# Perceiver layer: cross-attention, causal self-attention and quantised gated FFN

A Trainium2 kernel in Tile, and a series of changes to it. Each change is traced through the code, then its result is given.

The main loop takes 64 batch items in eight groups: for each item PE forms cross-attention scores and products, ScalarE takes exponentials and copies PSUM out, and DVE and Pool do maxima, normalisation and residual work. Between these parts `fill()` slips in steps of two streams, self-attention of the previous group and the quantised feed-forward of the group before that. A step may put its DVE work on the list `later` through `leave`; it is emitted when `clock` reaches its due tick, or when `run(k)` flushes its own stream. `tc.manual_schedule` keeps PE, ScalarE, DVE and Pool in emission order, so the place at which deferred work is emitted decides when a tile's slot comes free. The tags counted below are `mm` with four PSUM slots, `h` and `xn` with two slots each, and `hq` with one.

## The inputs

The reference program's inputs, by name, type and shape:

~~~text
x: float32 [64, 64, 256]
ctx_1024: float32 [64, 256, 256]
L0_xattn_Wq: float32 [256, 256]
L0_xattn_bq: float32 [256]
L0_xattn_Wk: float32 [256, 256]
L0_xattn_bk: float32 [256]
L0_xattn_Wv: float32 [256, 256]
L0_xattn_bv: float32 [256]
L0_xattn_Wo: float32 [256, 256]
L0_xattn_bo: float32 [256]
L0_attn_w_qkv: float32 [256, 768]
L0_attn_b_qkv: float32 [768]
L0_attn_w_out: float32 [256, 256]
L0_attn_b_out: float32 [256]
L0_ffn_w_gate: float32 [1024, 256]
L0_ffn_w_up: float32 [1024, 256]
L0_ffn_w_down: float32 [256, 1024]
~~~

## The kernel

This version passes the check below.

~~~python
from contextlib import ExitStack
import concourse.bass as bass
import concourse.tile as tile
from concourse import mybir
from concourse._compat import with_exitstack
F32 = mybir.dt.float32
BF16 = mybir.dt.bfloat16
AF = mybir.ActivationFunctionType
ALU = mybir.AluOpType
AX = mybir.AxisListType
PSUM = bass.MemoryType.PSUM
P = 128
D = 256
H = 16
E = D // H
KC = D // P
NJ = P // (2 * E)
B = 64
T = 64
S = 256
SC = S // P
G = 8
NG = B // G
NT = G * T
NI = NT // P
FF = 1024
FC = FF // P
MAGIC = 12582912.0
NEG = -3.0e38
EPS = 1e-5
@with_exitstack
def tile_perceiver(ctx: ExitStack, tc: tile.TileContext, a: dict, out: bass.AP):
    nc = tc.nc
    order = ctx.enter_context(ExitStack())
    const = ctx.enter_context(tc.tile_pool(name="const", bufs=1))
    io = ctx.enter_context(tc.tile_pool(name="io", bufs=3))
    act = ctx.enter_context(tc.tile_pool(name="act", bufs=2))
    att = ctx.enter_context(tc.tile_pool(name="att", bufs=2))
    small = ctx.enter_context(tc.tile_pool(name="small", bufs=4))
    ps_sc = ctx.enter_context(tc.tile_pool(name="ps_sc", bufs=1, space=PSUM))
    ps_mm = ctx.enter_context(tc.tile_pool(name="ps_mm", bufs=4, space=PSUM))
    def mm_tile(name, dtype=F32):
        return ps_mm.tile([P, 512 if dtype == F32 else 1024], dtype, tag="mm", name=name)
    def constant(name, dtype=F32, eng=None):
        src = a[name]
        t = const.tile(list(src.shape), dtype, name=name)
        (eng or nc.scalar).dma_start(t, src)
        return t
    def load_x(g):
        t = io.tile([P, NI, D], F32, tag="x", name=f"x_{g}", bufs=4)
        nc.sync.dma_start(t, a["x"][g])
        return t
    def load_ctx(bp):
        t = io.tile([P, KC, 2 * S], F32, tag="cT", name=f"cT_{bp}", bufs=2)
        nc.sync.dma_start(t, a["ctx"][bp])
        return t
    cTs = {0: load_ctx(0)}
    wT = {n: constant("w" + n, eng=nc.sync) for n in "kv"}
    bkc = constant("bk_c")
    xs = {0: load_x(0)}
    ident = constant("ident")
    wT["q"] = constant("wq", eng=nc.sync)
    par = constant("par")
    qpar = constant("qpar")
    bqc, bqkc = constant("bq_c"), constant("bqk_c")
    bqc, bqkc = constant("bq_c"), constant("bqk_c")
    sel = constant("sel", BF16)
    cTs[1] = load_ctx(1)
    wT["o"] = constant("wo", eng=nc.sync)
    causal = constant("causal")
    bvc, bv2c = constant("bv_c"), constant("bv2_c")
    brow = att.tile([P, 2, D], F32, tag="PT", name="brow")
    for i, name in enumerate(("bo_r", "bo2_r")):
        nc.scalar.dma_start(brow[:, i, :], a[name])
    xs[1] = load_x(1)
    wqkv = constant("wqkv", eng=nc.sync)
    wout = constant("wout", eng=nc.sync)
    ident16 = const.tile([P, P], BF16, name="ident16")
    nc.vector.tensor_copy(ident16, ident)
    magic = const.tile([P, 1], F32, name="magic")
    nc.gpsimd.memset(magic, MAGIC)
    mhalf = const.tile([P, NI], F32, name="mhalf")
    nc.gpsimd.memset(mhalf, -0.5)
    ones = const.tile([P, P], F32, name="ones")
    nc.gpsimd.memset(ones, 1.0)
    def query_bias(col, name):
        t = const.tile([P, KC, 2], F32, name=name)
        for hg in range(KC):
            nc.vector.tensor_scalar(t[:, hg, :], qpar, col[:, hg:hg + 1], None, ALU.mult)
        return t
    bqm, bqm2 = query_bias(bqc, "bqm"), query_bias(bqkc, "bqm2")
    def out_bias(w, vcol, brow, name):
        rep = att.tile([P, KC, P], F32, tag="PS", name=f"rep_{name}")
        nc.vector.tensor_copy(rep, vcol.unsqueeze(2).to_broadcast([P, KC, P]))
        pm = mm_tile(f"ob_{name}")
        for kc in range(KC):
            nc.tensor.matmul(pm[:, 0:D], rep[:, kc, :], w[:, kc, :], start=(kc == 0),
                             stop=(kc == KC - 1))
        t = const.tile([P, D], F32, name=name)
        nc.vector.tensor_tensor(t, pm[:, 0:D], brow, ALU.add)
        return t
    msl = []
    for i in range(2):
        t = const.tile([P, NJ, 32], BF16, name=f"msl_{i}")
        nc.gpsimd.memset(t, 0.0)
        msl.append(t)
    def load_quantised(name, ni, no, eng):
        raw = att.tile([P, ni, no], F32, tag="PT", name=f"wffn_{name}")
        eng.dma_start(raw, a["w" + name])
        flat = raw.rearrange("p c d -> p (c d)")
        part = small.tile([P, 1], F32, tag="wpart", name=f"wpart_{name}")
        nc.vector.tensor_reduce(part, flat, AX.X, ALU.add, apply_absolute_value=True)
        total = mm_tile(f"wtotal_{name}")
        nc.tensor.matmul(total[:, 0:1], ones, part, start=True, stop=True)
        unit = const.tile([P, 1], F32, name=f"unit_{name}")
        nc.vector.tensor_scalar(unit, total[:, 0:1], 1.0 / (P * ni * no), EPS, ALU.mult, ALU.max)
        scale = small.tile([P, 1], F32, tag="wscale", name=f"wscale_{name}")
        nc.vector.reciprocal(scale, unit)
        nc.vector.tensor_scalar(flat, flat, scale, MAGIC, ALU.mult, ALU.add)
        nc.vector.tensor_scalar(flat, flat, MAGIC + 1.0, MAGIC - 1.0, ALU.min, ALU.max)
        t = const.tile([P, ni, no], BF16, name=f"wq_{name}")
        nc.gpsimd.tensor_scalar(t.rearrange("p c d -> p (c d)"), flat, MAGIC, None, ALU.subtract)
        return t, unit
    def ln_stats(src, name, mv, tiles):
        for i in tiles:
            st = small.tile([P, 6], F32, tag="st", name=f"st_{name}_{i}")
            nc.vector.bn_stats(st, src[:, i, :])
            nc.vector.bn_aggr(mv[:, i, :], st)
    def ln_rstd(mv, name):
        var = small.tile([P, NI], F32, tag="var", name=f"var_{name}")
        nc.gpsimd.tensor_scalar(var, mv[:, :, 1], EPS, None, ALU.add)
        y = small.tile([P, NI], F32, tag="rstd", name=f"rstd_{name}")
        nc.gpsimd.tensor_tensor(y, var, mhalf, ALU.pow)
        t = small.tile([P, NI], F32, tag="newton", name=f"newton_{name}")
        nc.gpsimd.tensor_tensor(t, y, y, ALU.mult)
        nc.gpsimd.tensor_tensor(t, t, var, ALU.mult)
        nc.gpsimd.tensor_scalar(t, t, -0.5, 1.5, ALU.mult, ALU.add)
        nc.gpsimd.tensor_tensor(y, y, t, ALU.mult)
        return y
    def ln_apply(src, mv, y, name):
        xn = act.tile([P, NI, D], F32, tag="xn", name=f"xn_{name}", bufs=2)
        for i in range(NI):
            nc.vector.tensor_scalar(xn[:, i, :], src[:, i, :], mv[:, i, 0:1], y[:, i:i + 1],
                                    ALU.subtract, ALU.mult)
        return xn
    def moments(name):
        return small.tile([P, NI, 2], F32, tag="mv", name=f"mv_{name}")
    def transposed(src, name, t, kc):
        pt = mm_tile(f"tp_{name}_{kc}")
        for i in range(NI):
            nc.tensor.transpose(pt[:, i * P:(i + 1) * P], src[:, i, kc * P:(kc + 1) * P], ident)
        nc.scalar.copy(t[:, kc, :], pt)
    def features(w, c0, src, name):
        pm = mm_tile(name)
        for kc in range(KC):
            nc.tensor.matmul(pm, w[:, kc, c0:c0 + P], src[:, kc, :], start=(kc == 0),
                             stop=(kc == KC - 1))
        return pm
    def queries(w, bias, xnT, name, qm, hg):
        pm = features(w, hg * P, xnT, f"q_{name}_{hg}")
        for h in range(2):
            nc.scalar.activation(qm[:, hg, :, h, :], pm.rearrange("p (b q) -> p b q", q=T),
                                 AF.Identity, bias=bias[:, hg, h:h + 1], scale=qpar[:, h:h + 1])
    def keys(w, c0, bias, src, name, kT, hg):
        pm = features(w, c0 + hg * P, src, f"k_{name}_{hg}")
        nc.scalar.activation(kT[:, hg, :], pm, AF.Identity, bias=bias)
    def values(w, c0, src, name, v, i0):
        pm = mm_tile(f"v_{name}_{i0}")
        for i in range(2):
            for kc in range(KC):
                nc.tensor.matmul(pm[:, i * D:(i + 1) * D],
                                 src[:, kc, (i0 + i) * P:(i0 + i + 1) * P],
                                 w[:, kc, c0:c0 + D], start=(kc == 0), stop=(kc == KC - 1))
        nc.scalar.copy(v[:, i0:i0 + 2, :], pm.rearrange("p (i d) -> p i d", d=D))
    def add_projected(w, yT, xg, name, i):
        pm = mm_tile(f"o_{name}_{i}")
        for kc in range(KC):
            nc.tensor.matmul(pm[:, 0:D], yT[:, kc, i * P:(i + 1) * P], w[:, kc, :], start=(kc == 0),
                             stop=(kc == KC - 1))
        leave(0, lambda: nc.vector.tensor_tensor(xg[:, i, :], pm[:, 0:D], xg[:, i, :], ALU.add))
    def add_bias(xg, bias, i0):
        nc.gpsimd.tensor_tensor(xg[:, i0:i0 + 2, :], xg[:, i0:i0 + 2, :],
                                bias.unsqueeze(1).to_broadcast([P, 2, D]), ALU.add)
    def scores_max(n, qm, kT):
        sc = ps_sc.tile([P, NJ, 512], F32, tag="sc", name=f"sc_{n}")
        b, k0 = n % G, (n % 2) * S
        for hg in range(KC):
            for j in range(NJ):
                r = slice(2 * E * j, 2 * E * (j + 1))
                nc.tensor.matmul(sc[:, j, hg * S:(hg + 1) * S],
                                 qm[r, hg, b, :, :].rearrange("p h q -> p (h q)"),
                                 kT[r, hg, k0:k0 + S], start=True, stop=True)
        nm = small.tile([P, NJ, KC], F32, tag="nm", name=f"nm_{n}")
        nc.vector.tensor_reduce(nm, sc.rearrange("p j (c s) -> p j c s", s=S), AX.X, ALU.max,
                                negate=True)
        ms = msl[n % 2]
        nc.vector.tensor_copy(ms[:, :, 0:KC], nm)
        nc.vector.tensor_tensor(nm, nm, ms[:, :, 0:KC], ALU.subtract)
        nc.vector.tensor_copy(ms[:, :, KC:2 * KC], nm)
        nc.vector.tensor_tensor(ms[:, :, 2 * KC:3 * KC], nm, ms[:, :, KC:2 * KC], ALU.subtract)
        return ms
    def max_rows(n, ms):
        pt = mm_tile(f"mtp_{n}", BF16)
        nc.tensor.transpose(pt[:, 0:P], ms.rearrange("p j s -> p (j s)"), ident16)
        mT = small.tile([P, P], BF16, tag="mT", name=f"mT_{n}", bufs=2)
        nc.scalar.copy(mT, pt[:, 0:P])
        return mT
    def probabilities(n, qm, kT, mT):
        b, k0 = n % G, (n % 2) * S
        sc = ps_sc.tile([P, NJ, 512], F32, tag="sc", name=f"scT_{n}")
        for hg in range(KC):
            for j in range(NJ):
                r = slice(2 * E * j, 2 * E * (j + 1))
                nc.tensor.matmul(sc[:, j, hg * S:(hg + 1) * S], sel[r, hg, :],
                                 mT[r, :].unsqueeze(1).to_broadcast([2 * E, SC, P]),
                                 start=True, stop=False, skip_group_check=True)
            for c in range(SC):
                for j in range(NJ):
                    r = slice(2 * E * j, 2 * E * (j + 1))
                    o = hg * S + c * P
                    nc.tensor.matmul(sc[:, j, o:o + P], kT[r, hg, k0 + c * P:k0 + (c + 1) * P],
                                     qm[r, hg, b, :, :].rearrange("p h q -> p (h q)"),
                                     start=False, stop=True, skip_group_check=True)
        pT = att.tile([P, NJ, KC, SC, P], F32, tag="PT", name=f"PT_{n}")
        pS = att.tile([P, NJ, KC, P], F32, tag="PS", name=f"PS_{n}")
        for j in range(0, NJ, 2):
            nc.scalar.activation(pT[:, j:j + 2].rearrange("p j c k n -> p j (c k n)"), sc[:, j:j + 2, :],
                                 AF.Exp)
            nc.gpsimd.tensor_tensor(pS[:, j:j + 2], pT[:, j:j + 2, :, 0, :], pT[:, j:j + 2, :, 1, :],
                                    ALU.add)
        return pT, pS
    def cross_av(n, pT, pS, v, yT):
        av = mm_tile(f"av_{n}")
        for hg in range(KC):
            for c in range(SC):
                for j in range(NJ):
                    d0 = hg * P + 2 * E * j
                    nc.tensor.matmul(av[2 * E * j:2 * E * (j + 1), hg * P:(hg + 1) * P],
                                     v[:, (n % 2) * SC + c, d0:d0 + 2 * E], pT[:, j, hg, c, :],
                                     start=(c == 0), stop=(c == SC - 1))
        for hg in range(KC):
            for j in range(NJ):
                nc.tensor.matmul(av[2 * E * j:2 * E * (j + 1), D + hg * P:D + (hg + 1) * P],
                                 ones[:, 0:2 * E], pS[:, j, hg, :], start=True, stop=True)
        a4 = av.rearrange("p (c h q) -> p c h q", h=2, q=T)
        t = small.tile([P, 2 * KC, T], F32, tag="keep", name=f"keep_{n}", bufs=2)
        nc.scalar.activation(t, a4[:, :, 0, :], AF.Copy, scale=par[:, 0:1])
        leave(1, lambda: cross_out(n, a4, t, yT))
    def cross_out(n, a4, t, yT):
        nc.vector.scalar_tensor_tensor(t, a4[:, :, 1, :], par[:, 1:2], t, ALU.mult, ALU.add)
        nc.vector.reciprocal(t[:, KC:, :], t[:, KC:, :])
        b = n % G
        nc.vector.tensor_tensor(yT[:, :, b * T:(b + 1) * T], t[:, 0:KC, :], t[:, KC:, :], ALU.mult)
    def later_stats(src, name, mv, tiles):
        leave(0, lambda: ln_stats(src, name, mv, tiles))
    def self_attention(g, xg, yTa):
        nm = f"s{g}"
        d, s, pTs = {}, {}, {}
        def add_cross(i):
            if not i:
                d["mv"] = moments(nm)
            add_projected(wT["o"], yTa, xg, f"a{g}", i)
            later_stats(xg, nm, d["mv"], (i,))
        def root():
            d["y"] = ln_rstd(d["mv"], nm)
        def norm():
            d["xn"] = ln_apply(xg, d["mv"], d["y"], nm)
        def turn(kc):
            if not kc:
                d["xnT"] = act.tile([P, KC, NT], F32, tag="xnT", name=f"xnT_{nm}")
            transposed(d["xn"], nm, d["xnT"], kc)
        def query(hg):
            if not hg:
                d["qm"] = act.tile([P, KC, G, 2, T], F32, tag="sqm", name=f"sqm_{g}", bufs=1)
            queries(wqkv, bqm2, d["xnT"], nm, d["qm"], hg)
        def key(hg):
            if not hg:
                d["kT"] = act.tile([P, KC, NT], F32, tag="skT", name=f"skT_{g}", bufs=1)
            keys(wqkv, D, bqkc[:, KC + hg:KC + hg + 1], d["xnT"], nm, d["kT"], hg)
        def value(i0):
            if not i0:
                d["v"] = act.tile([P, NI, D], F32, tag="sv", name=f"sv_{g}", bufs=1)
            values(wqkv, 2 * D, d["xnT"], nm, d["v"], i0)
        def scores(hg, j0):
            scs = [mm_tile(f"ssc_{g}_{hg}_{j0 + i}") for i in range(2)]
            for b in range(G):
                for h in range(2):
                    for i in range(2):
                        r = slice(2 * E * (j0 + i), 2 * E * (j0 + i + 1))
                        nc.tensor.matmul(scs[i][h * T:(h + 1) * T, b * T:(b + 1) * T],
                                         d["qm"][r, hg, b, h, :], d["kT"][r, hg, b * T:(b + 1) * T],
                                         start=True, stop=True)
            for i in range(2):
                leave(0, lambda i=i: masked(hg, j0 + i, scs[i]))
        def masked(hg, j, sc):
            k = f"{nm}_{hg}_{j}"
            t = s[hg, j] = att.tile([P, G, T], F32, tag="s", name=f"s_{k}", bufs=4)
            nc.vector.tensor_tensor(t, sc.rearrange("p (b k) -> p b k", k=T),
                                    causal.unsqueeze(1).to_broadcast([P, G, T]), ALU.add)
            mx = small.tile([P, G], F32, tag="smax", name=f"smax_{k}")
            nc.vector.tensor_reduce(mx, t, AX.X, ALU.max)
            nc.gpsimd.tensor_tensor(t, t, mx.unsqueeze(2).to_broadcast([P, G, T]), ALU.subtract)
        def exps(hg, j0):
            for j in (j0, j0 + 1):
                nc.scalar.activation(s[hg, j], s[hg, j], AF.Exp)
        def normalise(hg, j0):
            for j in (j0, j0 + 1):
                leave(1, lambda j=j: divided(hg, j))
        def divided(hg, j):
            t = s[hg, j]
            tot = small.tile([P, G], F32, tag="stot", name=f"stot_{nm}_{hg}_{j}")
            nc.vector.reduce_sum(tot, t, axis=AX.X)
            nc.vector.reciprocal(tot, tot)
            nc.gpsimd.tensor_tensor(t, t, tot.unsqueeze(2).to_broadcast([P, G, T]), ALU.mult)
        def transpose(hg, j0):
            for j in (j0, j0 + 1):
                t = s.pop((hg, j))
                pt = mm_tile(f"stp_{g}_{hg}_{j}")
                for bp in range(G // 2):
                    nc.tensor.transpose(pt[:, bp * P:(bp + 1) * P],
                                        t[:, 2 * bp:2 * bp + 2, :].rearrange("p b k -> p (b k)"),
                                        ident)
                pT = pTs[hg, j] = att.tile([P, G // 2, P], F32, tag="spT", name=f"spT_{g}_{hg}_{j}",
                                           bufs=4)
                nc.scalar.copy(pT.rearrange("p b n -> p (b n)"), pt)
        def product(hg):
            if not hg:
                d["yT"] = act.tile([P, KC, NT], F32, tag="yT", name=f"yT_{nm}", bufs=3)
            av = [mm_tile(f"sav_{g}_{hg}_{bl}") for bl in range(2)]
            for bp in range(G // 2):
                for bl in range(2):
                    r = slice(bl * T, (bl + 1) * T)
                    for j in range(NJ):
                        d0 = hg * P + 2 * E * j
                        nc.tensor.matmul(av[bl][2 * E * j:2 * E * (j + 1), bp * P:(bp + 1) * P],
                                         d["v"][r, bp, d0:d0 + 2 * E], pTs[hg, j][r, bp, :], start=True,
                                         stop=True)
            for bl in range(2):
                a4 = av[bl].rearrange("p (bp h q) -> p bp h q", h=2, q=T)
                t = small.tile([P, G // 2, T], F32, tag="skeep", name=f"skeep_{g}_{hg}_{bl}", bufs=2)
                nc.scalar.activation(t, a4[:, :, 0, :], AF.Copy, scale=par[:, 0:1])
                leave(1, lambda bl=bl, a4=a4, t=t: keep(hg, bl, a4, t))
        def keep(hg, bl, a4, t):
            y4 = d["yT"][:, hg, :].rearrange("p (bp bl q) -> p bp bl q", bl=2, q=T)
            nc.vector.scalar_tensor_tensor(y4[:, :, bl, :], a4[:, :, 1, :], par[:, 1:2], t, ALU.mult,
                                           ALU.add)
        def add_self(i):
            if not i:
                mvs[g] = moments(f"f{g}")
            add_projected(wout, d["yT"], xg, nm, i)
            later_stats(xg, f"f{g}", mvs[g], (i,))
        def step(pe, lag, *calls):
            return pe, lag, lambda: [f(*k) for f, *k in calls]
        return [
            *(step(True, 1, (add_cross, i)) for i in range(NI)), step(False, 1, (root,)),
            step(False, 2, (norm,)), step(True, 1, (turn, 0)), step(True, 1, (turn, 1)),
            step(True, 1, (query, 0)),
            step(True, 1, (key, 0)), step(True, 1, (query, 1)), step(True, 1, (key, 1)),
            step(True, 1, (scores, 0, 0)), step(True, 1, (value, 0)), step(True, 1, (scores, 0, 2)),
            step(True, 1, (value, 2), (exps, 0, 0)), step(False, 1, (normalise, 0, 0), (exps, 0, 2)),
            step(True, 3, (transpose, 0, 0), (normalise, 0, 2)), step(True, 1, (scores, 1, 0)),
            step(True, 2, (transpose, 0, 2)), step(True, 1, (scores, 1, 2)),
            step(True, 1, (product, 0), (exps, 1, 0)), step(False, 1, (normalise, 1, 0), (exps, 1, 2)),
            step(True, 3, (transpose, 1, 0), (normalise, 1, 2)), step(False, 1, (add_bias, xg, bo2_r, 0)),
            step(True, 2, (transpose, 1, 2)), step(True, 1, (product, 1), (add_bias, xg, bo2_r, 2)),
            *(step(True, 1, (add_self, i)) for i in range(NI))]
    def row_scale(src, name):
        k = src.shape[1]
        amax = small.tile([P, k], F32, tag=f"amax{k}", name=f"amax_{name}")
        nc.vector.tensor_reduce(amax, src, AX.X, ALU.max, apply_absolute_value=True)
        nc.vector.tensor_scalar(amax, amax, EPS, None, ALU.max)
        scale = small.tile([P, k], F32, tag=f"qscale{k}", name=f"qscale_{name}")
        nc.vector.reciprocal(scale, amax)
        nc.vector.tensor_scalar(scale, scale, 127.0, None, ALU.mult)
        unit = small.tile([P, k], F32, tag=f"qunit{k}", name=f"qunit_{name}")
        nc.vector.tensor_scalar(unit, amax, 1.0 / 127.0, None, ALU.mult)
        return scale, unit
    def ffn(g, xg):
        nm = f"f{g}"
        d, h, hqs, units, scs = {}, {}, {}, {}, {}
        def root():
            d["mv"] = mvs.pop(g)
            d["y"] = ln_rstd(d["mv"], nm)
        def norm():
            d["xn"] = ln_apply(xg, d["mv"], d["y"], nm)
        def row_scales():
            leave(0, scale_rows)
        def scale_rows():
            scale, unit = row_scale(d["xn"], f"x{g}")
            u = d["u"] = small.tile([P, 2, NI], F32, tag="units", name=f"units_{g}", bufs=2)
            nc.vector.tensor_scalar(u[:, 0, :], unit, g_unit, None, ALU.mult)
            nc.vector.tensor_scalar(u[:, 1, :], unit, u_unit, None, ALU.mult)
            for i in range(NI):
                nc.vector.tensor_scalar(d["xn"][:, i, :], d["xn"][:, i, :], scale[:, i:i + 1], MAGIC,
                                        ALU.mult, ALU.add)
        def round_rows():
            d["q"] = act.tile([P, NI, D], BF16, tag="q", name=f"q_{nm}", bufs=1)
            nc.vector.tensor_scalar(d["q"], d["xn"], MAGIC, 127.0, ALU.subtract, ALU.min)
        def turn_rows():
            pt = mm_tile(f"qtp_{nm}", BF16)
            for i in range(NI):
                for kc in range(KC):
                    o = (i * KC + kc) * P
                    nc.tensor.transpose(pt[:, o:o + P], d["q"][:, i, kc * P:(kc + 1) * P], ident16)
            qT = d["qT"] = act.tile([P, NI, KC, P], BF16, tag="qT", name=f"qT_{nm}", bufs=1)
            nc.scalar.copy(qT.rearrange("p i k n -> p (i k n)"), pt)
        def gate_up(i, n0):
            gate, up = mm_tile(f"gate_{nm}_{i}_{n0}"), mm_tile(f"up_{nm}_{i}_{n0}")
            for w, pm in ((wg, gate), (wu, up)):
                for kc in range(KC):
                    nc.tensor.matmul(pm, d["qT"][:, i, kc, :], w[:, kc, n0:n0 + 512],
                                     start=(kc == 0), stop=(kc == KC - 1))
            if not n0:
                h[i] = act.tile([P, 1, FF], F32, tag="h", name=f"h_{nm}_{i}")
            sl = act.tile([P, 512], F32, tag="silu", name=f"silu_{nm}_{i}_{n0}")
            nc.scalar.activation(sl, gate, AF.Silu, scale=d["u"][:, 0, i:i + 1])
            leave(1, lambda: nc.vector.scalar_tensor_tensor(
                h[i][:, 0, n0:n0 + 512], up, d["u"][:, 1, i:i + 1], sl, ALU.mult, ALU.mult))
        def scale_hidden(i):
            scs[i], units[i] = row_scale(h[i], f"h{nm}_{i}")
            nc.vector.tensor_tensor(units[i], units[i], d_unit, ALU.mult)
        def scale_up(i):
            nc.scalar.activation(h[i], h[i], AF.Identity, scale=scs[i], bias=magic)
        def subtract(i):
            hq = hqs[i] = act.tile([P, FF], BF16, tag="hq", name=f"hq_{nm}_{i}", bufs=1)
            nc.vector.tensor_scalar(hq, h[i][:, 0, :], MAGIC, 127.0, ALU.subtract, ALU.min)
        def turn_hidden(i):
            pt = mm_tile(f"hqtp_{nm}_{i}", BF16)
            for k in range(FC):
                nc.tensor.transpose(pt[:, k * P:(k + 1) * P], hqs[i][:, k * P:(k + 1) * P], ident16)
            t = hqs[i] = act.tile([P, FC, P], BF16, tag="hqT", name=f"hqT_{nm}_{i}")
            nc.scalar.copy(t.rearrange("p k n -> p (k n)"), pt)
        def down(i):
            pm = mm_tile(f"down_{nm}_{i}")
            for k in range(FC):
                nc.tensor.matmul(pm[:, 0:D], hqs[i][:, k, :], wd[:, k, :], start=(k == 0),
                                 stop=(k == FC - 1))
            leave(0, lambda: nc.vector.scalar_tensor_tensor(
                xg[:, i, :], pm[:, 0:D], units[i], xg[:, i, :], ALU.mult, ALU.add))
        def first_half(i):
            if i >= 3:
                turn_hidden(i - 3)
            if i >= 2 and i - 2 < NI:
                scale_up(i - 2)
                leave(1, lambda: subtract(i - 2))
            if i < NI:
                gate_up(i, 0)
        def second_half(i):
            if i < NI:
                gate_up(i, 512)
            if i >= 3:
                down(i - 3)
            if 0 < i <= NI:
                leave(0, lambda: scale_hidden(i - 1))
        def store():
            nc.gpsimd.dma_start(out[g], xg)
        steps = [(False, 1, root), (False, 2, norm), (False, 1, row_scales), (False, 2, round_rows),
                 (True, 1, turn_rows)]
        for i in range(NI + 3):
            steps += [(True, 1, lambda i=i: first_half(i)), (True, 1, lambda i=i: second_half(i))]
        return steps + [(False, 1, store)]
    LEFT = 4
    streams = [[], []]
    count = [1, 1]
    ready = [0, 0]
    place = [0]
    later = []
    owner = [None]
    clock = [0]
    def leave(delay, f):
        later.append((clock[0] + delay, owner[0], f))
    def tick():
        clock[0] += 1
        flush()
    def flush(whose=None):
        go = [e for e in later if whose == "all" or e[0] <= clock[0] or (whose is not None and
                                                                        e[1] == whose)]
        later[:] = [e for e in later if e not in go]
        for _, _, f in go:
            f()
    def run(k):
        flush(k)
        owner[0] = k
        _, _, f = streams[k].pop(0)
        f()
        owner[0] = None
        if streams[k]:
            ready[k] = place[0] + streams[k][0][1]
    def fill():
        place[0] += 1
        tick()
        able = [k for k in range(2) if len(streams[k]) > LEFT * k and ready[k] <= place[0]]
        for k in list(able):
            if not streams[k][0][0]:
                run(k)
                if not streams[k] or ready[k] > place[0] or not streams[k][0][0]:
                    able.remove(k)
        if able:
            run(max(able, key=lambda k: (not k and len(streams[0]) > count[0] - NI,
                                         len(streams[k]) / count[k] - 0.25 * k)))
    def finish(k):
        flush("all")
        while streams[k]:
            run(k)
            flush("all")
    def begin(k, steps):
        if not streams[k]:
            ready[k] = place[0]
        streams[k] += steps
        count[k] = len(steps)
    mvs = {}
    qms, kTs, vs, yTs = {}, {}, {}, {}
    def prepare(g):
        nm = f"a{g}"
        mv = moments(nm)
        ln_stats(xs[g], nm, mv, range(NI))
        yield
        y = ln_rstd(mv, nm)
        yield
        xn = ln_apply(xs[g], mv, y, nm)
        yield
        xnT = act.tile([P, KC, NT], F32, tag="xnT", name=f"xnT_{nm}")
        for kc in range(KC):
            transposed(xn, nm, xnT, kc)
        qms[g] = act.tile([P, KC, G, 2, T], F32, tag="qm", name=f"qm_{g}")
        yTs[g] = act.tile([P, KC, NT], F32, tag="yT", name=f"yT_a{g}", bufs=3)
        yield
        for hg in range(KC):
            queries(wT["q"], bqm, xnT, nm, qms[g], hg)
            if g:
                add_bias(xs[g], bo_r, 2 * hg)
            yield
    def project(bp, half):
        if half == 0:
            kTs[bp] = att.tile([P, KC, 2 * S], F32, tag="kT", name=f"kT_{bp}")
        if half < 2:
            keys(wT["k"], 0, bkc[:, half:half + 1], cTs[bp], f"a{bp}", kTs[bp], half)
        if half == 2:
            vs[bp] = att.tile([P, 2 * SC, D], F32, tag="v", name=f"v_{bp}")
        if half >= 2:
            values(wT["v"], 0, cTs[bp], f"a{bp}", vs[bp], 2 * (half - 2))
        if half == 3 and bp + 2 < B // 2:
            cTs[bp + 2] = load_ctx(bp + 2)
    order.enter_context(tc.manual_schedule(engines={
        mybir.EngineType.PE, mybir.EngineType.Activation, mybir.EngineType.DVE,
        mybir.EngineType.Pool}))
    first = prepare(0)
    for _ in range(3):
        next(first)
        flush()
    for half in range(4):
        project(0, half)
    for _ in first:
        pass
    ms = scores_max(0, qms[0], kTs[0])
    bo_r = out_bias(wT["o"], bvc, brow[:, 0, :], "bo_r1")
    ahead = iter(())
    for n in range(B):
        g, b, bp = n // G, n % G, n // 2
        mT = max_rows(n, ms)
        flush()
        if b == 0 and g:
            finish(0)
            begin(0, self_attention(g - 1, xs[g - 1], yTs[g - 1]))
            if g > 1:
                begin(1, ffn(g - 2, xs[g - 2]))
        fill()
        if b == 2:
            next(ahead, None)
        flush()
        pT, pS = probabilities(n, qms[g], kTs[bp], mT)
        fill()
        flush()
        tick()
        if bp + 1 < B // 2:
            project(bp + 1, 2 * (n % 2))
        fill()
        flush()
        if n + 1 < B:
            ms = scores_max(n + 1, qms[(n + 1) // G], kTs[(n + 1) // 2])
        tick()
        cross_av(n, pT, pS, vs[bp], yTs[g])
        tick()
        next(ahead, None)
        fill()
        tick()
        if bp + 1 < B // 2:
            project(bp + 1, 2 * (n % 2) + 1)
        fill()
        if b == 1 and g + 1 < NG:
            if g > 2:
                while len(streams[1]) > count[1]:
                    run(1)
            if g:
                xs[g + 1] = load_x(g + 1)
            ahead = prepare(g + 1)
        if n == 0:
            bo2_r = out_bias(wout, bv2c, brow[:, 1, :], "bo_r2")
        elif n == 1:
            for i0 in range(0, NI, 2):
                add_bias(xs[0], bo_r, i0)
        elif n == 2:
            wg, g_unit = load_quantised("gate", KC, FF, nc.sync)
        elif n == 4:
            wu, u_unit = load_quantised("up", KC, FF, nc.sync)
        elif n == 6:
            wd, d_unit = load_quantised("down", FC, D, nc.sync)
    finish(0)
    begin(0, self_attention(NG - 1, xs[NG - 1], yTs[NG - 1]))
    begin(1, ffn(NG - 2, xs[NG - 2]))
    while streams[0]:
        fill()
        flush()
    begin(1, ffn(NG - 1, xs[NG - 1]))
    finish(1)
    order.close()
def _layouts(inputs):
    import ml_dtypes
    import numpy as np
    def f(name):
        return np.asarray(inputs[name], dtype=np.float32)
    def tiles(w):
        return w.reshape(w.shape[0] // P, P, w.shape[1]).transpose(1, 0, 2)
    def column(v):
        return v.reshape(-1, P).T
    def row(v):
        return np.broadcast_to(v, (P, v.shape[0]))
    bqkv = f("L0_attn_b_qkv")
    first = (np.arange(P) // E) % 2 == 0
    par = np.stack([first, ~first], 1).astype(np.float32)
    slot = np.arange(P) % 32
    sel = np.stack([(slot < 3 * KC) & (slot % KC == hg) for hg in range(KC)], 1)
    q = np.arange(P) % T
    r = {
        "x": f("x").reshape(NG, NI, P, D).transpose(0, 2, 1, 3),
        "ctx": f("ctx_1024").reshape(B // 2, 2 * S, KC, P).transpose(0, 3, 2, 1),
        "ident": np.eye(P, dtype=np.float32),
        "par": par,
        "qpar": par * E ** -0.5,
        "sel": np.broadcast_to(sel[:, :, None], (P, KC, P)).astype(ml_dtypes.bfloat16),
        "causal": np.where(np.arange(T)[None, :] <= q[:, None], 0.0, NEG).astype(np.float32),
        "bq_c": column(f("L0_xattn_bq")), "bk_c": column(f("L0_xattn_bk")),
        "bv_c": column(f("L0_xattn_bv")), "bo_r": row(f("L0_xattn_bo")),
        "bqk_c": column(bqkv[:2 * D]), "bv2_c": column(bqkv[2 * D:]),
        "bo2_r": row(f("L0_attn_b_out")),
        "wqkv": tiles(f("L0_attn_w_qkv")), "wout": tiles(f("L0_attn_w_out")),
        "wgate": tiles(f("L0_ffn_w_gate").T), "wup": tiles(f("L0_ffn_w_up").T),
        "wdown": tiles(f("L0_ffn_w_down").T),
    }
    for n in "qkvo":
        r["w" + n] = tiles(f("L0_xattn_W" + n).T)
    return {k: np.ascontiguousarray(v) for k, v in r.items()}
def kernel(**inputs):
    import concourse.bacc as _bacc
    import concourse.tile as _tile
    from concourse import mybir as _mybir
    from concourse.bass_utils import run_bass_kernel_spmd as _run
    nc = _bacc.Bacc("TRN2", target_bir_lowering=False, num_devices=1)
    arrays, args = {}, {}
    for name, arr in _layouts(inputs).items():
        arrays[f"in_{name}_dram"] = arr
        args[name] = nc.dram_tensor(f"in_{name}_dram", arr.shape, _mybir.dt.from_np(arr.dtype),
                                    kind="ExternalInput").ap()
    out = nc.dram_tensor("out_0_dram", (NG, P, NI, D), F32, kind="ExternalOutput").ap()
    with _tile.TileContext(nc) as tc:
        tile_perceiver(tc, args, out)
    r = _run(nc, [arrays], core_ids=[0])
    got = r.results[0]["out_0_dram"].reshape(NG, P, NI, D)
    return got.transpose(0, 2, 1, 3).reshape(B, T, D)
~~~

## The check

Each version is built for the chip and then run in the instruction-level simulator with its race detector on. The run must end, and the outputs must be finite and agree with the reference within bounds. A version can fail by a data race (a PSUM bank conflict among them), a semaphore race, a deadlock, NaN or inf, wrong values, a read of memory that it has not written, or a refusal by the build. The simulator fills memory that was never written with NaN and refuses most reads of bytes that still belong to an earlier tile. Tile gives a tile its slot at its first write; tiles of one tag take their slots in the order in which the code first writes them, while other ready work may be reordered; a deadlock over slots is found when the kernel is built.

## Change 1, to the kernel above

~~~diff
--- before.py
+++ after.py
@@ -442,7 +442,6 @@
                 turn_hidden(i - 3)
             if i >= 2 and i - 2 < NI:
                 scale_up(i - 2)
-                leave(1, lambda: subtract(i - 2))
             if i < NI:
                 gate_up(i, 0)
         def second_half(i):
@@ -450,6 +449,8 @@
                 gate_up(i, 512)
             if i >= 3:
                 down(i - 3)
+            if i >= 2 and i - 2 < NI:
+                leave(0, lambda: subtract(i - 2))
             if 0 < i <= NI:
                 leave(0, lambda: scale_hidden(i - 1))
         def store():
@@ -466,14 +467,10 @@
     place = [0]
     later = []
     owner = [None]
-    clock = [0]
     def leave(delay, f):
-        later.append((clock[0] + delay, owner[0], f))
-    def tick():
-        clock[0] += 1
-        flush()
+        later.append((place[0] + delay, owner[0], f))
     def flush(whose=None):
-        go = [e for e in later if whose == "all" or e[0] <= clock[0] or (whose is not None and
+        go = [e for e in later if whose == "all" or e[0] <= place[0] or (whose is not None and
                                                                         e[1] == whose)]
         later[:] = [e for e in later if e not in go]
         for _, _, f in go:
@@ -488,7 +485,7 @@
             ready[k] = place[0] + streams[k][0][1]
     def fill():
         place[0] += 1
-        tick()
+        flush()
         able = [k for k in range(2) if len(streams[k]) > LEFT * k and ready[k] <= place[0]]
         for k in list(able):
             if not streams[k][0][0]:
@@ -571,19 +568,16 @@
         pT, pS = probabilities(n, qms[g], kTs[bp], mT)
         fill()
         flush()
-        tick()
         if bp + 1 < B // 2:
             project(bp + 1, 2 * (n % 2))
         fill()
         flush()
         if n + 1 < B:
             ms = scores_max(n + 1, qms[(n + 1) // G], kTs[(n + 1) // 2])
-        tick()
         cross_av(n, pT, pS, vs[bp], yTs[g])
-        tick()
         next(ahead, None)
         fill()
-        tick()
+        flush()
         if bp + 1 < B // 2:
             project(bp + 1, 2 * (n % 2) + 1)
         fill()
~~~

The change drops `clock`, so that deferred work falls due by `place`, which only `fill` advances, and moves the deferral of `subtract(i - 2)` from `first_half` to `second_half`. Two things are to be checked: whether `subtract(i - 2)` is emitted before the first write of `h[i]` needs one of the two `h` slots, and whether `keep` and `cross_out` free their `mm` tiles in time for later matmuls.

Tag `h` has the two slots of pool `act`, and the first write of `h[i]` is the product that `gate_up(i, 0)` puts on `later` with delay 1. `first_half(2)` emits `scale_up(0)` and defers that product. The body of `second_half(2)` is reached only through `run(1)`, whose `flush(k)` first emits whatever stream 1 still has on the list. The product into `h[2]` therefore stands on DVE before `subtract(0)` is even deferred, and `tc.manual_schedule` names DVE, which keeps that order.

At the product both slots are taken: `h[0]` still has its reader `subtract(0)` to come, `h[1]` its `subtract(1)`. The product waits for the release of `h[0]`, the release waits for `subtract(0)`, and `subtract(0)` stands behind the product on DVE.

In tag `mm`, a `product` in the third `fill()` leaves two tiles for `keep`, `cross_av` adds `av`, and `next(ahead, None)` uses the fourth slot one tile at a time. The next `fill()` advances `place` and emits all three readers. The circle is over `h` alone.

Verdict: it deadlocks.

Result: the version deadlocked.

~~~text
DeadlockException: Deadlock detected!
Tile x_4_4118 (needed by I-4119, InstDMACopy from kernel.py::51) is waiting for a slot of tag 'x' of pool 'io' (bufs=4); all of that tag's slots are held by x_0_84, x_1_117, x_2_1328, x_3_2635.
Tile cT_13_3454 (needed by I-3455, InstDMACopy from kernel.py::55) is waiting for a slot of tag 'cT' of pool 'io' (bufs=2); all of that tag's slots are held by cT_11_2627, cT_12_2991.
Tile h_f0_2_3337 (needed by I-3355, InstTensorScalarPtr from kernel.py::417) is waiting for a slot of tag 'h' of pool 'act' (bufs=2); all of that tag's slots are held by h_f0_0_2915, h_f0_1_3000.
If the tiles on a line above must be live at the same time, raise bufs= for their tag or give some of them another tag.
  line 659, in kernel: with _tile.TileContext(nc) as tc:
~~~

## Change 2, to the kernel above

~~~diff
--- before.py
+++ after.py
@@ -578,12 +578,10 @@
         flush()
         if n + 1 < B:
             ms = scores_max(n + 1, qms[(n + 1) // G], kTs[(n + 1) // 2])
-        tick()
         cross_av(n, pT, pS, vs[bp], yTs[g])
-        tick()
         next(ahead, None)
         fill()
-        tick()
+        flush()
         if bp + 1 < B // 2:
             project(bp + 1, 2 * (n % 2) + 1)
         fill()
~~~

The change removes the `tick()` calls on either side of `cross_av` and turns the one after the following `fill()` into `flush()`. Two things are to be checked: whether the four `mm` slots suffice while `av` and any `product` tiles wait for `cross_out` and `keep` across `next(ahead)`, and whether a group's last `cross_out` is emitted before `add_cross` reads `yTa`.

`fill()` opens with `tick()`, so its PE step starts with no reader of delay 0 or 1 outstanding. In the third `fill()` of a pass the step that leaves most past the next `flush()` is `product`: two `mm` tiles whose `keep` is due one tick on. The `flush()` behind that `fill()` takes the delay-0 readers, such as `masked`. `cross_av` adds `av`, making three tiles. `next(ahead, None)` then needs one tile at a time, since `transposed` and `queries` emit their ScalarE reader right behind the matmuls. Three waiting and one rotating make four slots, and the fourth `fill()` ticks and emits all three readers before its own step. That step leaves at most two tiles past the `flush()` behind it, beside the one tile of `project`.

That same tick settles the second place. A group's last `cross_av` runs at `b == 7`, and its `cross_out` leaves the list in the fourth `fill()` of that pass. The `add_cross` steps of the group come into being in `begin(0, ...)` of the next pass, or after the loop for the last group. All eight 64-column slices of `yTa` have their DVE write emitted before PE's read.

Verdict: it passes the check.

Result: the version passed the check.

## Change 3, on top of change 2

~~~diff
--- before.py
+++ after.py
@@ -513,7 +513,8 @@
     def prepare(g):
         nm = f"a{g}"
         mv = moments(nm)
-        ln_stats(xs[g], nm, mv, range(NI))
+        for i0 in range(0, NI, 2):
+            later_stats(xs[g], nm, mv, (i0, i0 + 1))
         yield
         y = ln_rstd(mv, nm)
         yield
@@ -571,7 +572,6 @@
         pT, pS = probabilities(n, qms[g], kTs[bp], mT)
         fill()
         flush()
-        tick()
         if bp + 1 < B // 2:
             project(bp + 1, 2 * (n % 2))
         fill()
@@ -581,7 +581,6 @@
         cross_av(n, pT, pS, vs[bp], yTs[g])
         next(ahead, None)
         fill()
-        flush()
         if bp + 1 < B // 2:
             project(bp + 1, 2 * (n % 2) + 1)
         fill()
~~~

The change defers the statistics in `prepare` through `later_stats` in two pairs of tiles, and removes the `tick()` after `probabilities` and the `flush()` after the fourth `fill()`. Two things are to be checked: whether all `NI` entries of `mv` are written in program order before `ln_rstd` reads them, and whether the `mm` tiles of still-deferred readers leave slots for the tiles of `project`.

`later_stats` defers with delay 0, and each call binds its own `tiles`, so the pairs (0, 1) and (2, 3) stay distinct. In `prepare(0)` every `next(first)` is followed by `flush()`, which puts all four tiles' statistics on DVE before the second `next` reaches `ln_rstd`. For later groups the first `next` is the one at `b == 2`, directly in front of `flush()`; the second comes after `cross_av` of that pass. All four entries of `mv` are written before Pool reads `mv[:, :, 1]`.

The clock now moves only in `fill`, which first emits every outstanding reader and then runs at most one PE step. Before the first `project`, `flush()` takes the delay-0 readers, leaving two `keep` tiles or one `up`. Before the second `project` nothing is flushed, yet `product` leaves two tiles, `scores` two, and `second_half` two, `up` and that of `down`; `cross_out` went with the tick that opened the `fill`. `keys` or `values` adds one tile that ScalarE reads at once: three of four slots.

Verdict: it passes the check.

Result: the version passed the check.

## Change 4, to the kernel above

~~~diff
--- before.py
+++ after.py
@@ -488,7 +488,6 @@
             ready[k] = place[0] + streams[k][0][1]
     def fill():
         place[0] += 1
-        tick()
         able = [k for k in range(2) if len(streams[k]) > LEFT * k and ready[k] <= place[0]]
         for k in list(able):
             if not streams[k][0][0]:
@@ -499,10 +498,10 @@
             run(max(able, key=lambda k: (not k and len(streams[0]) > count[0] - NI,
                                          len(streams[k]) / count[k] - 0.25 * k)))
     def finish(k):
-        flush("all")
+        flush()
         while streams[k]:
             run(k)
-            flush("all")
+            flush()
     def begin(k, steps):
         if not streams[k]:
             ready[k] = place[0]
~~~

The change removes `tick()` from `fill` and replaces both `flush("all")` calls in `finish` with `flush()`. Two things are to be checked: whether every deferred call, the group's last `cross_out` included, is emitted before a step reads its result, and whether `mm` tiles awaiting `keep` or the `h` product leave enough slots where the clock stands still, as in the closing `while streams[0]` loop.

`cross_av` defers `cross_out` by one tick and the next line is `tick()`, so `yTa` is written on the spot. Within a stream, `run(k)` calls `flush(k)` before the step, which emits that stream's entries whatever their due tick: `divided` before `transpose`, `keep` before `add_self`, `scale_hidden` before `scale_up`. Across streams, `ffn` needs the additions and statistics of `add_self`, all of delay 0; the `flush()` in `finish(0)` or in the closing loop emits them before that `ffn` begins.

Behind every `fill()` stands a `flush()` or `tick()`, after the fifth with the `run(1)` loop of `b == 1` and one `max_rows` tile between. Only delay-1 readers outlast it: two `keep` tiles of stream 0, one `up` of stream 1, also with the clock at rest. A stream 1 step beside two `keep` tiles adds `gate` and `up`, making four, and `down` takes the slot of `gate`, which ScalarE has read. A stream 0 step beside one `up` makes three. The ticks before `cross_av` and both `project` calls clear the list, and `max_rows` meets two tiles.

Verdict: it passes the check.

Result: the version passed the check.

## Change 5, on top of change 4

~~~diff
--- before.py
+++ after.py
@@ -495,8 +495,7 @@
                 if not streams[k] or ready[k] > place[0] or not streams[k][0][0]:
                     able.remove(k)
         if able:
-            run(max(able, key=lambda k: (not k and len(streams[0]) > count[0] - NI,
-                                         len(streams[k]) / count[k] - 0.25 * k)))
+            run(max(able, key=lambda k: len(streams[k]) / count[k] - 0.4 * k))
     def finish(k):
         flush()
         while streams[k]:
~~~

The change drops the rule in `fill` that puts the first `NI` steps of stream 0 first, and raises the handicap of stream 1 from 0.25 to 0.4. Two things are to be checked: whether the four `mm` slots suffice for every new interleaving of `product`, `scores`, `gate_up` and `down`, and whether `prepare`, `self_attention` and `ffn` never need more than two `xn` slots at once.

A `fill()` runs one PE step, whichever stream wins, and `run(k)` first emits that stream's own deferred readers. The other stream can have only delay-1 readers outstanding: two `keep` tiles of stream 0 or one `up` of stream 1. Beside the two, `gate` and `up` make four, and `down` takes the slot of `gate`, which ScalarE has read. Beside one `up`, `product` or `scores` makes three. A `tick()` on each side of `cross_av` keeps `av` away from both. The choice of stream does not enter this count.

For `xn`, number a group's 40 fills. `prepare` writes its tile before fill 19 (`b == 3`) and reads it last after fill 23. Stream 0 starts at 31/31 against 25/20 - 0.4 = 0.85 or less, keeps the lead through `add_cross`, runs `norm` in fill 7 and `turn` in fills 8 and 9. `ffn` runs `norm` in fill 3, 11, 13 or 16 and `round_rows` in fill 6, 14, 16 or 19, the last pair only in group 7, where no `prepare` runs. These lifetimes are disjoint, and after the loop two users share two slots.

Verdict: it passes the check.

Result: the version passed the check.
